# A change to a kernel

A Trainium2 kernel in raw Bass for eight cores. Each change is traced through the code before it is run; then its result is given, and at the end why.

## The inputs

From the reference program:

~~~python
kernel_name = 'mk_recurrent_d1_jaxref_1024_700f85'
~~~

The reference program's inputs, by name, type and shape, before any split over the cores:

~~~text
L0_attn_hidden_states: float32 [16, 2048, 1024]
L0_attn_Wq: float32 [1024, 1024]
L0_attn_Wk: float32 [1024, 1024]
L0_attn_Wv: float32 [1024, 1024]
L0_attn_Wc: float32 [1024, 1024]
L0_attn_terrace_mix: float32 [64]
L0_attn_index_decays: float32 [16, 64]
L0_attn_mega_decays: float32 [16]
L0_ffn_w_gate: int32 [3072, 1024]
L0_ffn_w_up: int32 [3072, 1024]
L0_ffn_w_down: int32 [1024, 3072]
~~~

## The kernel

This version passes the check below. Parts that the changes do not touch are left out, as marked.

~~~python
import numpy as np
import ml_dtypes
import concourse.bass as bass
import concourse.mybir as mybir
from concourse.bass_utils import run_bass_kernel_spmd
F32 = mybir.dt.float32
BF16 = mybir.dt.bfloat16
I32 = mybir.dt.int32
U8 = mybir.dt.uint8
AF = mybir.ActivationFunctionType
ALU = mybir.AluOpType
AXX = mybir.AxisListType.X
bf = ml_dtypes.bfloat16
NB, L, D, H, DH, SEG, R, NCH, FF = 2, 2048, 1024, 16, 64, 64, 32, 16, 3072
EPS_LN = 1e-5
EPS_W = 1e-5
NEG = -1e30
LN2 = 0.6931471805599453
C_TANH = 1.0 / 254.0
C_OUT = 0.5 / 127.0 ** 3
NHC = 24
PERM = [15 - j // 2 if j % 2 == 0 else j // 2 for j in range(16)]
POS = {c: j for j, c in enumerate(PERM)}
UNITS = [(0, 0, "W", 0, 0), (1, 1, "H", 15, 0), (2, 2, "H", 1, 0), (3, 0, "H", 15, 1), (4, 1, "H", 14, 0),
# ... lines 25 to 29 left out
UNIT_AT = {u[0]: u for u in UNITS}
PIECES = [u for u in UNITS if u[2] != "T"]
NPC = len(PIECES)
PIDX = {(k, c, a): x for x, (h, sl, k, c, a) in enumerate(PIECES)}
G_END = (PIDX[("H", 3, 0)] + 1, NPC)
CW = 576
def pcs_table():
    out = []
    for pos in range(16):
        c = PERM[pos]
        for part, k0, k1 in ((0, 0, min(8, c)), (1, 8, c)):
            for g in range(4):
                if k0 + g < k1:
                    out.append((pos, part, g, k0 // 4, (k1 - k0 - g + 3) // 4, k0 + g))
        if c > 0:
            out.append((pos, 2, (c - 1) % 4, (c - 1) // 4, 0, c - 1))
        out.append((pos, 3, c % 4, c // 4, 1, c))
    return out
PCS = pcs_table()
PCS_END = [max(x for x, u in enumerate(PCS) if u[2] == g) for g in range(4)]
E_OFF = {c: 64 * c * (c - 1) for c in range(16)}
E_LEN = 64 * 16 * 15
def piece_span(c, part):
    return (0, min(1024, 128 * c)) if part == 0 else (1024, 128 * c - 1024)
def vw_table():
    out = []
    for m in range(16):
        out.append((1, m, max(16, 2 * m + 1), 7 + m // 2, 9 + m // 2))
    for m in range(8):
        out.append((0, m, 0 if m == 0 else 2 * m + 1, 17 + m // 2, 23 + m // 4))
    return out
VW = vw_table()
NVW = len(VW)
NVB = 8
NWG = 4
SH = 12
HS_PCS = (31, 32, 34, 35)
HS_PCE, HS_W, HS_WE = 4, 5, 6
HS_KVE = (25, 17)
HS_Y = (28, 20)
HS_YE = (29, 21)
class Chain:
    def __init__(self, eng, sem):
        self.eng, self.sem, self.n = eng, sem, 0
        self.at = (sem, 0)
    def did(self, inst, sem=None, count=0):
        if sem is None:
            self.n += 1
            sem, count = self.sem, self.n
        inst.then_inc(sem, 1)
        self.at = (sem, count)
    def ready(self):
        self.after(self.at)
    def after(self, at):
        if at[1] > 0:
            self.eng.wait_ge(*at)
class K:
    def __init__(self):
# ... lines 88 to 91 left out
        names = ["bar", "const", "su_a", "su_v", "su_p", "vself", "aself", "pself",
                 "wv", "wvr", "wst", "wc", "cl", "cs0", "cs1", "cs2", "cs3", "cd0", "cd1", "cd2", "cd3",
                 "st", "mv", "rs", "lnx", "lntr", "lncp", "xns",
                 "qk", "qe", "ke", "kt", "kte", "ve", "sq0", "sq1", "skt0", "skt1", "sv0", "sv1", "sv2",
                 "S", "mx", "ex", "df", "fx", "C", "rt", "ews", "ewt", "ewe", "pcs", "pce", "w", "we",
                 "vw", "kv", "kve", "y", "ye", "yo0", "yo1",
                 "ld0", "ld1", "lt0", "lt1", "lk0", "lk1",
                 "gu", "th", "a", "dn", "wf", "t2", "g", "go0", "go1", "lw0", "lw1", "lw2", "lw3", "wd0", "wd1", "wd2", "wd3", "xb",
                 "fy0", "fy1", "s", "sx", "xo"]
        names += ["wp%d" % i for i in range(8)] + ["wr%d" % i for i in range(8)] + ["lc%d" % i for i in range(4)] + ["pd%d" % i for i in range(4)] + ["x%d" % i for i in range(6)] + ["fx%d" % i for i in range(8)] + ["fg%d" % i for i in range(4)] + ["fo%d" % i for i in range(8)]
        self.sem = {n: nc.alloc_semaphore("s_" + n) for n in names}
    def _declare_io(self):
        nc = self.nc
        t = lambda n, s, d, k: nc.dram_tensor(n, s, d, kind=k).ap()
        ei = "ExternalInput"
        self.x = t("x", [NB, L, D], F32, ei)
        self.wqkT = t("wqkT", [8, 128, 2 * D], F32, ei)
        self.wvT = t("wvT", [128, 8 * D], F32, ei)
# ... lines 110 to 124 left out
        self.c_bd = t("c_bd", [128, 128], F32, ei)
        self.out = t("out", [NB, L, D], F32, "ExternalOutput")
        i = "Internal"
        self.scr_gu = t("scr_gu", [NHC, 128, 2048], BF16, i)
        self.scr_wd = t("scr_wd", [2, 128, NHC, 512], BF16, i)
        self.scr_qk = t("scr_qk", [8, 128, 2 * D], BF16, i)
        self.scr_v = t("scr_v", [128, 8 * D], BF16, i)
        self.xnD = t("xnD", [NB, 4, 128, 8 * 512], BF16, i)
        self.qD = t("qD", [NB, 8, 128, L], BF16, i)
        self.qtD = t("qtD", [NB, 8, 128, L], BF16, i)
        self.kD = t("kD", [NB, 8, 128, L], BF16, i)
        self.ktD = t("ktD", [NB, 8, 128, NCH * 128], BF16, i)
        self.vD = t("vD", [NB, 8, 128, NCH * 128], BF16, i)
        self.yD = t("yD", [NB, 8, 128, L], BF16, i)
        self.gD = t("gD", [NB, L, D], BF16, i)
    def _alloc_sbuf(self):
        nc = self.nc
        A = lambda n, s, d: nc.alloc_sbuf_tensor(n, s, d).ap()
# ... lines 143 to 163 left out
        SIZE = 201472
# ... lines 165 to 168 left out
        def carve(n, dt):
            o = self.at // width[dt]
            self.at += n * width[dt]
            assert self.at <= SIZE, (self.at, SIZE)
            return views[dt][:, o:o + n]
# ... lines 174 to 190 left out
        self.at = 0
        self.xf = [carve(D, F32) for _ in range(8)]
        self.tf = [carve(D, F32) for _ in range(2)]
        self.wc_sb = carve(8 * D, BF16)
# ... lines 195 to 230 left out
        self.kv_sb = [carve(512, BF16) for _ in range(2)]
        self.y_st = [carve(512, BF16) for _ in range(2)]
        assert self.at <= x_at
        self.at = x_at
# ... lines 235 to 242 left out
    def _alloc_psum(self):
        nc = self.nc
        P = lambda n, s, d: nc.alloc_psum_tensor(n, s, d).ap()
        self.ps_s = P("ps_s", [128, 2048], F32)
        self.ps_xy = P("ps_xy", [128, 1024], F32)
        self.ps_pm = P("ps_pm", [128, 1024], F32)
        self.ps_x, self.ps_y = self.ps_xy[:, 0:512], self.ps_xy[:, 512:1024]
        self.ps_p, self.ps_m = self.ps_pm[:, 0:512], self.ps_pm[:, 512:1024]
        self.slot = [self.ps_s[:, 0:1024], self.ps_s[:, 1024:2048]]
        self.ps_mb = self.ps_m.bitcast(BF16)
        self.ps_pb = self.ps_p.bitcast(BF16)
        self.ring = (self.slot[0], self.slot[1], self.ps_p)
    def barrier(self, e, k):
        e.drain().then_inc(self.sem["bar"], 1)
        e.wait_ge(self.sem["bar"], 5 * (k + 1))
# ... lines 258 to 260 left out
            def _(t):
                self.pe_program(t)
            @blk.vector
            def _(v):
                self.dve_program(v)
            @blk.scalar
            def _(s):
                self.act_program(s)
            @blk.gpsimd
            def _(g):
                self.pool_program(g)
            @blk.sync
            def _(sy):
                self.sp_program(sy)
        return self.nc
    def wtile(self, kk):
        return (kk // 2) * 512 + (kk % 2) * 192
    def dup(self, t):
        return t.unsqueeze(2).broadcast_to([128, t.shape[1], 2])
    def pool_program(self, g):
        s = self.sem
        g.memset(self.zero_sb, 0.0).then_inc(s["su_p"], 1)
        g.memset(self.Call, 0.0).then_inc(s["su_p"], 1)
        g.wait_ge(s["x3"], 16)
        for p in range(8):
            if p == 1:
                g.wait_ge(s["x5"], 16)
            g.dma_start(out=self.wqk_sb[p], in_=self.wqkT[p]).then_inc(s["wp%d" % p], 16)
        g.dma_start(out=self.wv_sb, in_=self.wvT).then_inc(s["wv"], 16)
        for b in range(NB):
            if b > 0:
                self.pool_out(g, b - 1)
            g.wait_ge(s["lntr"], NCH * (b + 1))
            for par in range(2):
                g.memset(self.Ews[par], 0.0)
            g.memset(self.Ew, 0.0).then_inc(s["su_p"], 1)
            g.wait_ge(s["su_p"], 3 + b)
            self.barrier(g, 2 * b)
            self.pool_main(g, b)
            self.barrier(g, 2 * b + 1)
        self.pool_out(g, NB - 1)
    def pool_out(self, g, b):
        s = self.sem
        for lc in range(NCH):
            it = b * NCH + lc
            g.wait_ge(s["sx"], it + 1)
            g.wait_ge(s["fx%d" % (lc % 8)], 16 * (2 * b + lc // 8 + 1))
            g.tensor_tensor(out=self.xf[lc % 8], in0=self.tf[lc % 2], in1=self.xf[lc % 8],
                            op=ALU.add).then_inc(s["xo"], 1)
    def pool_gu(self, g, u):
        s = self.sem
        if u >= NWG:
            g.wait_ge(s["gu"], 2 * (u - NWG + 1))
            g.wait_ge(s["cs%d" % (u % NWG)], 16 * (u // NWG))
        g.dma_start(out=self.wgu[u % NWG], in_=self.wguT[u]).then_inc(s["lc%d" % (u % NWG)], 16)
    def pool_wd(self, g, dh):
        s = self.sem
        for q in range(4):
            if dh == 1:
                if q < 3:
                    g.wait_ge(s["wf"], q + 1)
                else:
                    g.wait_ge(s["dn"], 4)
                g.wait_ge(s["cd%d" % q], 16)
            g.dma_start(out=self.wd[:, 3072 * q:3072 * q + 3072].rearrange("p (u m) -> p u m", u=6),
                        in_=self.wdT[6 * q:6 * q + 6, :, 512 * dh:512 * dh + 512].rearrange("u p m -> p u m")
                        ).then_inc(s["pd%d" % q], 16)
    def pool_main(self, g, b):
# ... lines 329 to 333 left out
        for i in range(17):
            n = b * H + i
            for hs in range(32):
                kind, u, part = self.ffn_part(16 * i + hs // 2 - SH)
                if b == 0 and hs % 2 == 0:
                    if kind == "gu" and part == 1 and u + NWG - 1 < NHC:
                        self.pool_gu(g, u + NWG - 1)
                    if kind == "dn" and u == 3 and part == 1:
                        self.pool_wd(g, 1)
                if i < 16 and hs in (20, 22):
                    self.pool_ews(g, b, n, (hs - 20) // 2)
                if i > 0 and hs in (1, 3):
                    self.pool_ews(g, b, n - 1, 2 + hs // 2)
                if i == 16 and hs == 4:
                    g.wait_ge(s["pcs"], 4 * H * (b + 1))
                    g.dma_start(out=self.wc_sb.rearrange("p (c m) -> p c m", c=8),
                                in_=self.wcT).then_inc(s["wc"], 16)
                if i > 0 and hs in (HS_YE[1] + 1, HS_YE[0] + 1):
                    jp = 1 if hs == HS_YE[1] + 1 else 0
                    m = n - 1
                    hh = m % H
                    g.wait_ge(s["ye"], 2 * m + (1 if jp == 1 else 2))
                    for half in range(2):
                        t0 = 1024 * jp + 512 * half
                        g.dma_start(out=self.yD[b, hh // 2, 64 * (hh % 2):64 * (hh % 2) + 64, t0:t0 + 512],
                                    in_=self.y_st[jp][64 * half:64 * half + 64, :]).then_inc(s["yo%d" % jp], 16)
                self.pool_ffn(g, b, i, hs)
    def ewt_at(self, n, q):
        return 768 * (q + 4 * (n % 2) if q < 2 else q)
    def pool_ews(self, g, b, n, q):
        s = self.sem
        gq = 4 * n + q
        g.wait_ge(s["rt"], 2 * n + q // 2 + 1)
        if gq - 2 >= 4 * b * H:
            g.wait_ge(s["ewt"], gq - 1)
        g.tensor_tensor(
            out=self.Ews[q % 2].rearrange("p (c m) -> p c m", c=4)[:, :, 64:256],
            in0=self.Ew[:, 1024 * q:1024 * q + 1024].rearrange("p (c m) -> p c m", c=4)[:, :, 64:256],
            in1=self.rt[q // 2][:, 4 * (q % 2):4 * (q % 2) + 4].unsqueeze(2).broadcast_to([128, 4, 192]),
            op=ALU.mult).then_inc(s["ews"], 1)
    def pool_ffn(self, g, b, i, hs):
        s = self.sem
        o = self.dn_done(i, hs)
        if o is None:
            return
        blk = o // 8
        O = 32 * b + o
        tc, dh = o % 4, (o % 8) // 4
        t0 = 512 * blk + 128 * tc
        g.wait_ge(s["g"], O + 1)
        g.dma_start(out=self.gD[b, t0:t0 + 128, 512 * dh:512 * dh + 512],
                    in_=self.g_st[o % 2]).then_inc(s["go%d" % (o % 2)], 16)
    def ffn_part(self, p):
        if p < 0 or p >= 256:
            return ("no", 0, 0)
        blk, G, q = p // 64, (p // 16 % 4) * 4 + p % 16 // 4, p % 4
        if G < 12:
            return ("gu", blk * NHC + 2 * G + q // 2, q % 2)
        return ("dn", blk * 8 + 2 * (G - 12) + q // 2, q % 2)
    def dn_done(self, i, hs):
        kind, u, part = self.ffn_part(i * 16 + hs // 2 - 1 - SH)
        return u if hs % 2 == 0 and kind == "dn" and part == 1 else None
    def sp_program(self, sy):
        s = self.sem
        for dst, src in ((self.id_sb, self.c_id), (self.tmr_sb, self.tm_row)):
            sy.dma_start(out=dst, in_=src).then_inc(s["const"], 16)
        for lc in range(6):
            self.sp_x(sy, 0, lc)
        for b in range(NB):
            if b == 0:
                self.sp_late(sy)
                self.sp_xn(sy, 0, 0)
            else:
                self.sp_out(sy, b - 1)
                sy.dma_start(out=self.wv_sb, in_=self.scr_v).then_inc(s["wvr"], 16)
                for p in range(4, 8):
                    self.sp_wqk(sy, p)
            for p in range(16):
                half, w = p // 8, 16 * b + p
                j = p % 2
                cols = slice(1024 * half, 1024 * half + 1024)
                sy.wait_ge(s["qe"], w + 1)
                sy.dma_start(out=self.qD[b, p % 8][:, cols], in_=self.q_st[j]).then_inc(s["sq%d" % j], 16)
                sy.dma_start(out=self.qtD[b, p % 8][:, cols], in_=self.qt_st[j]).then_inc(s["sq%d" % j], 16)
                sy.wait_ge(s["ke"], w + 1)
                sy.dma_start(out=self.kD[b, p % 8][:, cols], in_=self.k_st[j]).then_inc(s["sq%d" % j], 16)
                if p > 0:
                    self.sp_kt(sy, b, p - 1)
                if p in (1, 5, 9):
                    self.sp_xn(sy, b, (p + 3) // 4)
# ... lines 424 to 429 left out
            for lc in range(NCH):
# ... lines 431 to 436 left out
                if lc == 3:
                    if b > 0:
                        for k in range(4):
                            sy.wait_ge(s["fo%d" % k], 32 * b)
                    sy.wait_ge(s["sq0"], 48 * (8 * b + 5))
                    self.sp_heads(sy, b, 0)
# ... lines 443 to 452 left out
            self.barrier(sy, 2 * b + 1)
        self.sp_out(sy, NB - 1)
        for k in range(8):
            sy.wait_ge(s["fo%d" % k], 32 * NB)
    def sp_late(self, sy):
        s = self.sem
        for dst, src in ((self.half_sb, self.c_half), (self.hm_sb, self.c_hm), (self.hu_sb, self.c_hu),
                         (self.wm0_sb, self.c_wm0), (self.wm_sb, self.c_wm), (self.tw_col, self.tm_col),
                         (self.idc_sb, self.idec_c), (self.idr_sb, self.idec_r),
                         (self.mdr_sb, self.mdec_r), (self.pw_sb, self.c_pw), (self.bd_sb, self.c_bd)):
            sy.dma_start(out=dst, in_=src).then_inc(s["cl"], 16)
    def sp_wqk(self, sy, p):
        sy.dma_start(out=self.wqk_sb[p], in_=self.scr_qk[p]).then_inc(self.sem["wr%d" % p], 16)
    def sp_x(self, sy, b, lc):
        s = self.sem
        sy.dma_start(out=self.xin[lc % 6],
                     in_=self.x[b, lc * 128:lc * 128 + 128, :]).then_inc(s["x%d" % (lc % 6)], 16)
    def x_count(self, b, lc):
        return b * len(range(lc % 6, NCH, 6)) + lc // 6 + 1
    def sp_xf(self, sy, b, u):
        s = self.sem
        lc = self.out_chunk(u)
        if u >= 8:
            sy.wait_ge(s["fo%d" % (u % 8)], 16 * (2 * b + u // 8))
        sy.dma_start(out=self.xf[u % 8], in_=self.x[b, lc * 128:lc * 128 + 128, :]).then_inc(s["fx%d" % (u % 8)], 16)
    def sp_gf(self, sy, b, u):
        s = self.sem
        lc = self.out_chunk(u)
        if u >= 4:
            sy.wait_ge(s["sx"], b * NCH + u - 3)
        if u == 4:
            for j in range(2):
                sy.wait_ge(s["go%d" % j], 16 * 16 * (b + 1))
        sy.dma_start(out=self.gf[u % 4], in_=self.gD[b, lc * 128:lc * 128 + 128, :]).then_inc(s["fg%d" % (u % 4)], 16)
    def out_chunk(self, u):
        return (u + 8) % 16
    def sp_yf(self, sy, b, k):
        s = self.sem
        q = (k + 2) % 4
        if k >= 2:
            sy.wait_ge(s["s"], b * NCH + 4 * (k - 1))
        if k == 2:
            sy.wait_ge(s["yo0"], 32 * (b + 1) * H)
        sy.dma_start(out=self.yf[k % 2].rearrange("p (c m) -> p c m", c=8),
                     in_=self.yD[b].rearrange("c p m -> p c m")[:, :, 512 * q:512 * q + 512]
                     ).then_inc(s["fy%d" % (k % 2)], 16)
    def sp_ostore(self, sy, b, u):
        s = self.sem
        lc = self.out_chunk(u)
        sy.wait_ge(s["xo"], b * NCH + u + 1)
        sy.dma_start(out=self.out[b, lc * 128:lc * 128 + 128, :], in_=self.xf[u % 8]).then_inc(s["fo%d" % (u % 8)], 16)
    def sp_out(self, sy, b):
        s = self.sem
        nxt = b + 1 if b + 1 < NB else None
        for u in range(4, 8):
            self.sp_xf(sy, b, u)
        for u in range(NCH):
            if u > 0:
                self.sp_ostore(sy, b, u - 1)
            if 4 <= u + 3 < NCH:
                self.sp_gf(sy, b, u + 3)
            if u in (4, 8):
                self.sp_yf(sy, b, u // 4 + 1)
            if 8 <= u + 5 < NCH:
                self.sp_xf(sy, b, u + 5)
            if nxt is not None:
                if u >= 9 and u % 2 == 1:
                    self.sp_wqk(sy, u // 2 - 4)
                if u == 11:
                    self.sp_xn(sy, nxt, 0)
        self.sp_ostore(sy, b, NCH - 1)
    def v_count(self, b, n, j):
        return b * len(range(j, NCH, 3)) + len(range(j, n, 3))
    def sp_xn(self, sy, b, q):
        s = self.sem
        sy.wait_ge(s["lncp"], b * NCH + 4 * q + 4)
        sy.dma_start(out=self.xnD[b, q].rearrange("p (c m) -> p c m", c=8),
                     in_=self.xn.rearrange("p (c m) -> p c m", c=8)[:, :, 512 * q:512 * q + 512]
                     ).then_inc(s["xns"], 16)
    def sp_kt(self, sy, b, p):
        s = self.sem
        sy.wait_ge(s["kte"], 16 * b + p + 1)
        cols = slice(1024 * (p // 8), 1024 * (p // 8) + 1024)
        sy.dma_start(out=self.ktD[b, p % 8][:, cols], in_=self.kt_st[p % 2]).then_inc(s["skt%d" % (p % 2)], 16)
    def sp_main(self, sy, b):
        s = self.sem
# ... lines 539 to 542 left out
        for i in range(17):
# ... lines 544 to 547 left out
            for c in range(NCH):
# ... lines 549 to 560 left out
                if i == 16 and c == 2:
                    sy.wait_ge(s["S"], NPC * H * (b + 1))
                    for lc in range(4):
                        self.sp_xf(sy, b, lc)
                if i == 16 and c == 3 and b + 1 < NB:
                    sy.wait_ge(s["gu"], 2 * 4 * NHC * (b + 1))
                    for lc in range(6):
# ... lines 568 to 578 left out
    def sp_cast(self, sy, kind, u, part):
        s = self.sem
        if kind == "gu" and part == 1 and u < NHC:
            sy.wait_ge(s["lc%d" % (u % NWG)], 16 * (u // NWG + 1))
            sy.dma_start(out=self.scr_gu[u], in_=self.wgu[u % NWG]).then_inc(s["cs%d" % (u % NWG)], 16)
            if 4 <= u < 8:
                self.sp_wds(sy, u - 4, 0)
        if kind == "dn" and part == 0 and 4 <= u < 8:
            self.sp_wds(sy, u - 4, 1)
    def sp_wds(self, sy, q, dh):
        s = self.sem
        sy.wait_ge(s["pd%d" % q], 16 * (dh + 1))
        sy.dma_start(out=self.scr_wd[dh, :, 6 * q:6 * q + 6, :],
                     in_=self.wd[:, 3072 * q:3072 * q + 3072].rearrange("p (u m) -> p u m", u=6)
                     ).then_inc(s["cd%d" % q], 16)
    def sp_heads(self, sy, b, i):
        s = self.sem
        n = b * H + i
        j = i % 2
        if i >= 2:
            sy.wait_ge(s["S"], NPC * (n - 1))
        p, r0 = i // 2, 64 * (i % 2)
        for half in range(2):
            sy.dma_start(out=self.qd[j][64 * half:64 * half + 64, :],
                         in_=self.qD[b, p, r0:r0 + 64, :]).then_inc(s["ld%d" % j], 16)
            sy.dma_start(out=self.kd[j][64 * half:64 * half + 64, :],
                         in_=self.kD[b, p, r0:r0 + 64, :]).then_inc(s["ld%d" % j], 16)
    def sp_qt(self, sy, b, i):
# ... lines 607 to 610 left out
        if i >= 2:
            sy.wait_ge(s["y"], 2 * (n - 1))
        for half in range(2):
            sy.dma_start(out=self.qtd[j][64 * half:64 * half + 64, :],
                         in_=self.qtD[b, p, r0:r0 + 64, :]).then_inc(s["lt%d" % j], 16)
        if i % 2 == 0:
# ... lines 617 to 620 left out
    def sp_gu(self, sy, b, u):
        s = self.sem
        U = 4 * NHC * b + u
        if U >= NWG:
            sy.wait_ge(s["gu"], 2 * (U - NWG + 1))
        if NHC <= U < NHC + NWG:
            sy.wait_ge(s["cs%d" % (U % NWG)], 16 * (NHC // NWG))
        sy.dma_start(out=self.wgu[U % NWG], in_=self.scr_gu[u % NHC]).then_inc(s["lw%d" % (U % NWG)], 16)
    def sp_block(self, sy, b, blk, after=None):
        s = self.sem
        if after is not None:
            sy.wait_ge(s["gu"], 2 * (4 * NHC * b + after + 1))
        sy.dma_start(out=self.xb, in_=self.xnD[b, blk]).then_inc(s["xb"], 16)
        if blk == 0 and b > 0:
            self.sp_wd(sy, b, 0, 0)
    def sp_wd(self, sy, b, blk, dh):
        s = self.sem
        B = 4 * b + blk
        for q in range(4):
            if dh == 0:
                if blk > 0 and q == 0:
                    sy.wait_ge(s["dn"], 8 * B)
            elif q < 3:
                sy.wait_ge(s["wf"], 3 * B + q + 1)
            else:
                sy.wait_ge(s["dn"], 8 * B + 4)
            if B == 1 and dh == 0:
                sy.wait_ge(s["cd%d" % q], 32)
            sy.dma_start(out=self.wd[:, 3072 * q:3072 * q + 3072].rearrange("p (u m) -> p u m", u=6),
                         in_=self.scr_wd[dh, :, 6 * q:6 * q + 6, :]).then_inc(s["wd%d" % q], 16)
    def act_program(self, a):
        s = self.sem
        ch = Chain(a, s["aself"])
        self.act_setup(a)
        for b in range(NB):
            for lc in range(8):
                self.act_xt(a, b, lc)
            self.act_proj(a, b)
            self.barrier(a, 2 * b)
            self.act_main(a, b)
            self.barrier(a, 2 * b + 1)
    def act_xt(self, a, b, lc):
        s = self.sem
        it = b * NCH + lc
        q = lc // 4
        if lc % 4 == 0:
            a.wait_ge(s["mv"], 4 * b + q + 1)
            a.activation(out=self.rstd[q % 2], in_=self.rstd[q % 2], func=AF.Sqrt).then_inc(s["rs"], 1)
        a.wait_ge(s["st"], 4 * b + q + 1)
        if it >= 2:
            a.wait_ge(s["lntr"], it - 1)
        a.activation(out=self.xt[lc % 2], in_=self.xin[lc % 6], func=AF.Identity,
                     scale=self.rstd[q % 2][:, lc % 4:lc % 4 + 1],
                     bias=self.nmr[q % 2][:, lc % 4:lc % 4 + 1]).then_inc(s["lnx"], 1)
        if 1 <= lc < 11:
            a.wait_ge(s["lnx"], it)
            a.dma_start(out=self.xin[(lc + 5) % 6],
                        in_=self.x[b, (lc + 5) * 128:(lc + 5) * 128 + 128, :]).then_inc(s["x%d" % ((lc + 5) % 6)], 16)
    def act_setup(self, a):
        s = self.sem
        a.wait_ge(s["const"], 16 * 2)
        a.activation(out=self.omt, in_=self.tmr_sb, func=AF.Sigmoid, scale=-1.0).then_inc(s["su_a"], 1)
    def act_decays(self, a):
        s = self.sem
        a.wait_ge(s["cl"], 16 * 11)
        a.activation(out=self.tw_col, in_=self.tw_col, func=AF.Sigmoid)
        a.activation(out=self.eid1, in_=self.idc_sb, func=AF.Exp)
        a.activation(out=self.idr_sb, in_=self.idr_sb, func=AF.Exp).then_inc(s["su_a"], 1)
        a.wait_ge(s["su_v"], 1)
        a.activation(out=self.mega, in_=self.lnm, func=AF.Exp).then_inc(s["su_a"], 1)
    def act_tpow(self, a, h):
        s = self.sem
        if h >= 2:
            a.wait_ge(s["su_v"], h)
        a.activation(out=self.tpow[h % 2], in_=self.pw_sb, func=AF.Exp,
                     scale=self.lnm[:, h:h + 1]).then_inc(s["su_a"], 1)
    def act_proj(self, a, b):
        s = self.sem
        for p in range(16):
            j, w = p % 2, 16 * b + p
            if p < 8:
                self.act_xt(a, b, 8 + p)
            a.wait_ge(s["qk"], 48 * b + 2 * p + 2)
            if p >= 2:
                a.wait_ge(s["sq%d" % j], 48 * (w // 2))
            a.activation(out=self.k_st[j], in_=self.unit(b, 2 * p + 1), func=AF.Copy).then_inc(s["ke"], 1)
            if p > 0:
                self.act_kt(a, b, p - 1)
        for lc in range(NCH):
            a.wait_ge(s["qk"], 48 * b + 33 + lc)
            if lc >= 3:
                a.wait_ge(s["sv%d" % (lc % 3)], 16 * self.v_count(b, lc, lc % 3))
            a.activation(out=self.v_st[lc % 3], in_=self.unit(b, 32 + lc), func=AF.Copy).then_inc(s["ve"], 1)
            if lc == 0:
                self.act_kt(a, b, 15)
            if b == 0:
                if lc == 0:
                    self.act_decays(a)
                self.act_tpow(a, lc)
    def act_kt(self, a, b, p):
        s = self.sem
        j, w = p % 2, 16 * b + p
        a.wait_ge(s["kt"], w + 1)
        if p >= 2:
            a.wait_ge(s["skt%d" % j], 16 * (w // 2))
        a.activation(out=self.kt_st[j], in_=self.ps_mb, func=AF.Copy).then_inc(s["kte"], 1)
    def unit(self, b, gi):
        return (self.slot[0], self.slot[1], self.ps_xy)[(gi + (0 if b == 0 else NCH)) % 3]
    def out_unit(self, lc):
        return (self.slot[0], self.slot[1], self.ps_xy)[lc % 3]
    def act_main(self, a, b):
        s = self.sem
        a.wait_ge(s["su_p"], 3 + b)
        for i in range(17):
            n = b * H + i
            for hs in range(32):
                self.act_ffn(a, b, i, hs)
                if i < 16 and hs in (16, 30):
                    self.act_factor(a, n, hs // 30)
                if i > 0:
                    self.act_second(a, n - 1, hs)
                if hs not in UNIT_AT:
                    continue
                h, sl, kind, c, part = UNIT_AT[hs]
                if kind == "T":
                    if c < 2 and i < 16:
                        self.act_ewt(a, n, c)
                    if c >= 2 and i > 0:
                        self.act_ewt(a, n - 1, c)
                elif i < 16:
                    if kind == "W":
                        self.act_window(a, n, c, sl)
                    else:
                        self.act_piece(a, n, c, part, sl)
    def act_window(self, a, n, q, sl):
        s = self.sem
        hp = n % 2
# ... lines 758 to 768 left out
    def act_piece(self, a, n, c, part, sl):
        s = self.sem
        hp, j = n % 2, 16 * part + POS[c]
        m0, w = piece_span(c, part)
        e0 = E_OFF[c] + m0
        a.wait_ge(s["mx"], NPC * n + PIDX[("H", c, part)] + 1)
        a.activation(out=self.E[:, e0:e0 + w], in_=self.ring[sl][:, 0:w], func=AF.Exp,
                     bias=self.nm[hp][:, j:j + 1], accum_out=self.acc[hp][:, j:j + 1]).then_inc(s["ex"], 1)
    def act_factor(self, a, n, g):
        s = self.sem
        a.wait_ge(s["df"], 2 * n + g + 1)
        if n > 0:
            a.wait_ge(s["C"], 2 * (n - 1) + g + 1)
        a.activation(out=self.f[g], in_=self.diff[g], func=AF.Exp).then_inc(s["fx"], 1)
    def act_ewt(self, a, n, q):
        s = self.sem
        a.wait_ge(s["ewt"], 4 * n + q + 1)
        k = 2 * (n - 1) if q < 2 else 2 * n
        if k > 0:
            a.wait_ge(s["y"], k)
        o = self.ewt_at(n, q)
        a.activation(out=self.EwT[:, o:o + 768], in_=self.ps_pb[:, 0:768],
                     func=AF.Copy).then_inc(s["ewe"], 1)
    def act_second(self, a, m, hs):
        s = self.sem
        if hs == HS_PCE:
            a.wait_ge(s["pcs"], 4 * m + 4)
            if m > 0:
                a.wait_ge(s["w"], m)
            a.activation(out=self.pcs_sb, in_=self.ps_m, func=AF.Copy).then_inc(s["pce"], 1)
        if hs == HS_WE:
            a.wait_ge(s["w"], m + 1)
            if m > 0:
                a.wait_ge(s["vw"], NVW * m)
            a.activation(out=self.w2.rearrange("p (k t) -> p k t", t=2), in_=self.dup(self.ps_m),
                         func=AF.Copy).then_inc(s["we"], 1)
        for jp, end in ((1, 16), (0, 24)):
            if hs == HS_KVE[jp]:
                k = 2 * m + (1 if jp == 1 else 2)
                a.wait_ge(s["kv"], NVW * m + end)
                if m > 0:
                    a.wait_ge(s["y"], k - 2)
                a.activation(out=self.kv_sb[jp], in_=self.ps_m, func=AF.Copy).then_inc(s["kve"], 1)
        for jp in range(2):
            if hs == HS_YE[jp]:
                k = 2 * m + (1 if jp == 1 else 2)
                a.wait_ge(s["y"], k)
                if m > 0:
                    a.wait_ge(s["yo%d" % jp], 32 * m)
                a.activation(out=self.y_st[jp], in_=self.ps_m, func=AF.Copy).then_inc(s["ye"], 1)
    def act_ffn(self, a, b, i, hs):
        s = self.sem
        if hs % 2 == 0:
            kind, u, part = self.ffn_part(16 * i + hs // 2 - SH)
            if kind == "gu" and part == 1:
                U = 4 * NHC * b + u
                a.wait_ge(s["gu"], 2 * U + 1)
                if U >= 2:
                    a.wait_ge(s["a"], 2 * (U - 2) + 1)
                a.activation(out=self.th[U % 2], in_=self.ps_x, func=AF.Tanh, scale=C_TANH).then_inc(s["th"], 1)
        o = self.dn_done(i, hs)
        if o is not None:
            O = 32 * b + o
            a.wait_ge(s["dn"], O + 1)
            if O > 0:
                a.wait_ge(s["g"], O)
            a.activation(out=self.t2, in_=(self.ps_x if o % 2 == 0 else self.ps_y), func=AF.Tanh,
                         scale=0.5 * C_OUT).then_inc(s["t2"], 1)
    def dve_program(self, v):
        ch = Chain(v, self.sem["vself"])
        for b in range(NB):
# ... lines 840 to 845 left out
                    self.dve_xn(v, ch, b, lc - 4)
                self.dve_rstd(v, ch, b, 1)
                for lc in range(4, 8):
                    self.dve_xn(v, ch, b, lc)
                for lc in range(8, 12):
                    self.dve_stats(v, ch, b, lc)
                self.dve_rstd(v, ch, b, 2)
            else:
                for lc in range(2):
                    self.dve_stats(v, ch, b, lc)
                nst = 2
                for lc in range(NCH):
                    self.dve_out(v, ch, b - 1, lc)
                    if lc >= 3 and lc % 2 == 1:
                        self.dve_xn(v, ch, b, lc // 2 - 1)
                    if nst < 12 and lc in (0, 1, 2, 4, 6, 8, 9, 10, 12, 14):
                        self.dve_stats(v, ch, b, nst)
                        if nst % 4 == 3:
                            self.dve_rstd(v, ch, b, nst // 4)
                        nst += 1
                self.dve_xn(v, ch, b, 7)
            self.dve_proj(v, ch, b)
            self.barrier(v, 2 * b)
            self.dve_main(v, ch, b)
            self.barrier(v, 2 * b + 1)
        for lc in range(NCH):
            self.dve_out(v, ch, NB - 1, lc)
    def dve_decays(self, v, ch):
        s = self.sem
        def op(inst):
            ch.did(inst)
            ch.ready()
# ... lines 878 to 897 left out
    def dve_T4(self, v, ch, h):
        s = self.sem
        v.wait_ge(s["su_a"], 4 + h)
        ch.did(v.tensor_tensor(out=self.tnrm.rearrange("p (j r) -> p j r", j=4),
                               in0=self.bd_sb.rearrange("p (j r) -> p j r", j=4),
                               in1=self.norm[:, 32 * h:32 * h + 32].unsqueeze(1).broadcast_to([128, 4, 32]),
                               op=ALU.mult))
        ch.ready()
        ch.did(v.tensor_tensor(out=self.T4[:, 128 * h:128 * h + 128], in0=self.tpow[h % 2], in1=self.tnrm,
                               op=ALU.mult), s["su_v"], 2 + h)
        ch.ready()
    def dve_stats(self, v, ch, b, lc):
        s = self.sem
        k, q = lc % 4, lc // 4
        mv = self.mv[q % 2]
        v.wait_ge(s["x%d" % (lc % 6)], 16 * self.x_count(b, lc))
        bn = self.bn[:, 12 * k:12 * k + 12]
        ch.ready()
        ch.did(v.bn_stats(out=bn[:, 0:6], in_=self.xin[lc % 6][:, 0:512]))
        ch.did(v.bn_stats(out=bn[:, 6:12], in_=self.xin[lc % 6][:, 512:1024]))
        ch.ready()
        ch.did(v.bn_aggr(out=mv[:, 2 * k:2 * k + 2], in_=bn))
    def dve_rstd(self, v, ch, b, q):
        s = self.sem
        mvv = self.mv[q % 2].rearrange("p (k t) -> p k t", t=2)
        if 4 * b + q >= 2:
            v.wait_ge(s["lnx"], 16 * b + 4 * q - 4)
        ch.ready()
        ch.did(v.tensor_scalar_add(out=self.rstd[q % 2].unsqueeze(2), in0=mvv[:, :, 1:2], scalar1=EPS_LN),
               s["mv"], 4 * b + q + 1)
        v.wait_ge(s["rs"], 4 * b + q + 1)
        ch.did(v.reciprocal(out=self.rstd[q % 2], in_=self.rstd[q % 2]))
        ch.ready()
        ch.did(v.scalar_tensor_tensor(out=self.nmr[q % 2].unsqueeze(2), in0=mvv[:, :, 0:1], scalar=-1.0,
                                      in1=self.rstd[q % 2].unsqueeze(2), op0=ALU.mult, op1=ALU.mult),
               s["st"], 4 * b + q + 1)
    def ln_bank(self, lc):
        return self.ps_mb if lc < 8 and lc % 2 == 1 else self.ps_pb
    def dve_xn(self, v, ch, b, lc):
        s = self.sem
        it = b * NCH + lc
        xnv = self.xn.rearrange("p (c m) -> p c m", c=8)
        v.wait_ge(s["lntr"], it + 1)
        if b > 0 and lc == 0:
            v.wait_ge(s["xns"], 64 * b)
        ch.did(v.tensor_copy(out=xnv[:, :, lc * 128:lc * 128 + 128],
                             in_=self.ln_bank(lc).rearrange("p (c m) -> p c m", c=8)), s["lncp"], it + 1)
# ... lines 945 to 1011 left out
    def dve_window(self, v, ch, n, q, sl):
        s = self.sem
        x = PIDX[("W", q, 0)]
        v.wait_ge(s["S"], NPC * n + x + 1)
        ps = self.ring[sl].rearrange("p (k m) -> p k m", k=2)[:, :, 0:384].rearrange("p k (j m) -> p k j m", j=2)
        ch.did(v.tensor_reduce(out=self.nm[n % 2][:, 32 + 4 * q:36 + 4 * q].rearrange("p (k j) -> p k j", k=2),
                               in_=ps, axis=AXX, op=ALU.max, negate=True), s["mx"], NPC * n + x + 1)
        self.at_max = ch.at
    def dve_piece(self, v, ch, n, c, part, sl):
        s = self.sem
        x = PIDX[("H", c, part)]
        j = 16 * part + POS[c]
        m0, w = piece_span(c, part)
        v.wait_ge(s["S"], NPC * n + x + 1)
        ch.did(v.tensor_reduce(out=self.nm[n % 2][:, j:j + 1], in_=self.ring[sl][:, 0:w], axis=AXX, op=ALU.max,
                               negate=True), s["mx"], NPC * n + x + 1)
        self.at_max = ch.at
    def group(self, t, g, k):
        return t.rearrange("p (t j) -> p t j", j=16)[:, 0:k, 8 * g:8 * g + 8]
    def dve_nmin(self, v, ch, n, g):
        ch.after(self.at_max)
        ch.did(v.tensor_reduce(out=self.nmin, in_=self.group(self.nm[n % 2], g, 3).rearrange("p t j -> p j t"),
                               axis=AXX, op=ALU.min))
        self.at_nmin = ch.at
    def dve_diff(self, v, ch, n, g):
        s = self.sem
        ch.after(self.at_nmin)
        if n > 0:
            v.wait_ge(s["fx"], 2 * (n - 1) + g + 1)
        ch.did(v.tensor_tensor(out=self.diff[g].rearrange("p (t j) -> p t j", t=3),
                               in0=self.nmin.unsqueeze(1).broadcast_to([128, 3, 8]),
                               in1=self.group(self.nm[n % 2], g, 3), op=ALU.subtract), s["df"], 2 * n + g + 1)
    def dve_facc(self, v, ch, n, g):
        s = self.sem
        v.wait_ge(s["fx"], 2 * n + g + 1)
        v.wait_ge(s["ex"], NPC * n + G_END[g])
        ch.did(v.tensor_tensor(out=self.facc.rearrange("p (t j) -> p t j", t=3),
                               in0=self.f[g].rearrange("p (t j) -> p t j", t=3),
                               in1=self.group(self.acc[n % 2], g, 3), op=ALU.mult))
        self.at_facc = ch.at
    def dve_Z(self, v, ch, n, g):
        ch.after(self.at_facc)
        ch.did(v.reduce_sum(out=self.acc[n % 2][:, 48 + 8 * g:56 + 8 * g],
                            in_=self.facc.rearrange("p (t j) -> p j t", t=3), axis=AXX))
        self.at_Z = ch.at
    def dve_rr(self, v, ch, n, g):
        ch.after(self.at_Z)
        ch.did(v.reciprocal(out=self.rr.rearrange("p (t j) -> p t j", t=2),
                            in_=self.acc[n % 2].rearrange("p (t j) -> p t j", t=4)[:, 2:4, 8 * g:8 * g + 8]))
        self.at_rr = ch.at
    def dve_rt(self, v, ch, n, g):
        s = self.sem
        ch.after(self.at_rr)
        if n > 0:
            v.wait_ge(s["ews"], 4 * (n - 1) + 2 * g + 2)
        ch.did(v.tensor_scalar_mul(out=self.rt[g], in0=self.rr[:, 0:8], scalar1=self.tw_col), s["rt"], 2 * n + g + 1)
    def dve_fr(self, v, ch, n, g):
        ch.after(self.at_rr)
        ch.did(v.tensor_tensor(out=self.fr.rearrange("p (t j) -> p t j", t=3),
                               in0=self.f[g].rearrange("p (t j) -> p t j", t=3),
                               in1=self.rr[:, 8:16].unsqueeze(1).broadcast_to([128, 3, 8]), op=ALU.mult))
        self.at_fr = ch.at
# ... lines 1074 to 1089 left out
    def dve_vw(self, v, ch, m, hs):
        s = self.sem
        p = (m % H) // 2
        vo = 64 * (m % 2)
        for k, (jp, M, lo, at, on_pe) in enumerate(VW):
            if at != hs:
                continue
# ... lines 1097 to 1101 left out
            if n >= NVB:
                v.wait_ge(s["kv"], n - NVB + 1)
            nr = 16 * jp + 16 - lo
            w = self.w2.rearrange("p (k r t) -> p k r t", k=16, t=2)[:, M, lo:lo + nr, :]
            vv = self.v[p % 2][:, 128 * M + vo:128 * M + vo + 64].rearrange("p (e t) -> p e t", t=2)
            ch.did(v.tensor_tensor(out=self.vwb[n % NVB][:, (lo - 16 * jp) * 64:1024]
                                   .rearrange("p (r e t) -> p r e t", e=32, t=2),
                                   in0=w.unsqueeze(2).broadcast_to([128, nr, 32, 2]),
                                   in1=vv.unsqueeze(1).broadcast_to([128, nr, 32, 2]), op=ALU.mult),
                   s["vw"], n + 1)
    def dve_ffn(self, v, ch, b, i, hs):
        s = self.sem
        p = i * 16 + hs // 2 - SH
        if hs % 2 == 1:
            kind, u, part = self.ffn_part(p)
            if kind == "gu" and part == 1:
                U = 4 * NHC * b + u
# ... lines 1119 to 1122 left out
        if hs % 2 == 0:
            kind, u, part = self.ffn_part(p - 1)
            if kind == "gu" and part == 1:
                U = 4 * NHC * b + u
# ... lines 1127 to 1133 left out
        if o is not None:
            O = 32 * b + o
# ... lines 1136 to 1141 left out
    def dve_out(self, v, ch, b, lc):
        s = self.sem
        it = b * NCH + lc
        v.wait_ge(s["s"], it + 1)
        v.wait_ge(s["fg%d" % (lc % 4)], 16 * (4 * b + lc // 4 + 1))
        if lc >= 2:
            v.wait_ge(s["xo"], it - 1)
        ch.did(v.scalar_tensor_tensor(out=self.tf[lc % 2], in0=self.out_unit(lc), scalar=0.5 * C_OUT,
                                      in1=self.gf[lc % 4], op0=ALU.mult, op1=ALU.mult), s["sx"], it + 1)
    def pe_program(self, t):
        s = self.sem
        t.wait_ge(s["const"], 16 * 2)
        for b in range(NB):
            if b == 0:
                for lc in range(8):
# ... lines 1157 to 1167 left out
            self.barrier(t, 2 * b + 1)
        t.wait_ge(s["wc"], 16 * NB)
        for lc in range(NCH):
            self.pe_out(t, NB - 1, lc)
    def pe_ln(self, t, b, lc):
        s = self.sem
        it = b * NCH + lc
        t.wait_ge(s["lnx"], it + 1)
        k = it if lc >= 8 else it - 1
        if lc >= 2 and k > 0:
            t.wait_ge(s["lncp"], k)
        for dc in range(8):
            mm = t.matmul(self.ln_bank(lc)[:, dc * 128:dc * 128 + 128], self.xt[lc % 2][:, dc * 128:dc * 128 + 128],
                          self.id_sb, start=True, stop=True, is_transpose=True)
        mm.then_inc(s["lntr"], 1)
# ... lines 1183 to 1197 left out
    def unit_freed(self, t, b, gi):
        s = self.sem
        if gi < 0:
            if b > 0:
                t.wait_ge(s["sx"], b * NCH + gi + 1)
        elif gi >= 32:
            t.wait_ge(s["ve"], b * NCH + gi - 31)
        elif gi % 2 == 0:
            t.wait_ge(s["qe"], 16 * b + gi // 2 + 1)
        else:
            t.wait_ge(s["ke"], 16 * b + gi // 2 + 1)
    def pe_proj(self, t, b):
        s = self.sem
        for gi in range(48):
            self.unit_freed(t, b, gi - 3)
            ps = self.unit(b, gi)
            if gi < 32:
                w, j = gi // 2, gi % 2
                half, p = w // 8, w % 8
                if j == 0:
                    if p == 0:
                        t.wait_ge(s["lncp"], NCH * b + 8 * half + 8)
                    t.wait_ge(s["%s%d" % (("wp", "wr")[b], p)], 16)
                for dc in range(8):
                    for k in range(2):
                        c0 = dc * L + 1024 * half + 512 * k
                        mm = t.matmul(ps[:, 512 * k:512 * k + 512],
                                      self.wqk_sb[p][:, D * j + 128 * dc:D * j + 128 * dc + 128],
# ... lines 1226 to 1245 left out
    def pe_kt(self, t, b, p):
        s = self.sem
        w = 16 * b + p
        t.wait_ge(s["ke"], w + 1)
        if p > 0:
            t.wait_ge(s["kte"], w)
        for c in range(8):
            mm = t.matmul(self.ps_mb[:, c * 128:c * 128 + 128],
                          self.k_st[p % 2][:, 128 * c:128 * c + 128], self.id_sb,
                          start=True, stop=True, is_transpose=True)
        mm.then_inc(s["kt"], 1)
# ... lines 1257 to 1289 left out
        before = [u for u in UNITS[:x] if u[1] == sl]
# ... lines 1291 to 1336 left out
    def pe_pcs(self, t, n, q):
        s = self.sem
        t.wait_ge(s["C"], 2 * n + q // 2 + 1)
        if q == 0:
            if n % H > 0:
                t.wait_ge(s["ye"], 2 * n)
            t.matmul(self.ps_m, self.zero_sb, self.T4[:, 0:512], start=True, stop=False)
        for x, (pos, part, g, o, nk, kb) in enumerate(PCS):
# ... lines 1345 to 1380 left out
    def pe_second(self, t, b, m, hs):
# ... lines 1382 to 1385 left out
        if hs == HS_W:
# ... lines 1387 to 1390 left out
            mm.then_inc(s["w"], 1)
        for k, (jp, M, lo, at, on_pe) in enumerate(VW):
            if on_pe != hs:
                continue
# ... lines 1395 to 1398 left out
            if k == 16:
                t.wait_ge(s["ye"], 2 * m + 1)
            t.wait_ge(s["vw"], n + 1)
            kt = self.kt[p % 2][:, 128 * M + vo:128 * M + vo + 64]
            b0 = 16 * jp
            if lo < b0 + 8:
                mm = t.matmul(self.ps_m[0:64, 64 * (lo - b0):512], kt, self.vwb[n % NVB][:, 64 * (lo - b0):512],
                              start=M == 0, stop=M == 8 * jp + 3)
            l1 = max(lo, b0 + 8)
            mm = t.matmul(self.ps_m[64:128, 64 * (l1 - b0 - 8):512], kt, self.vwb[n % NVB][:, 64 * (l1 - b0):1024],
                          start=M == 0, stop=M == 8 * jp + 7, tile_position=(0, 64))
            mm.then_inc(s["kv"], 1)
        for jp in range(2):
            if hs == HS_Y[jp]:
                self.pe_y(t, b, m, jp)
    def pe_y(self, t, b, m, jp):
        s = self.sem
        h = m % H
# ... lines 1417 to 1419 left out
        ew = self.EwT
        k = 2 * m + (1 if jp == 1 else 2)
        t.wait_ge(s["kve"], k)
        t.wait_ge(s["ewe"], 4 * m + 4)
        if jp == 1:
            t.wait_ge(s["lt%d" % (m % 2)], 32 * (8 * b + (m % H) // 2 + 1))
        for rr in range(8):
            for half in range(2):
                r = 16 * jp + 8 * half + rr
                rb = 64 * half
                t.matmul(self.ps_m[rb:rb + 64, 64 * rr:64 * rr + 64], self.kv_sb[jp][rb:rb + 64, 64 * rr:64 * rr + 64],
                         self.qtd[m % 2][rb:rb + 64, 64 * r:64 * r + 64], start=rr == 0, stop=False,
                         tile_position=(rb, rb))
        for kk in range(4):
            for half in range(2):
                c = 8 * jp + 4 * half + kk
                o = self.ewt_at(m, POS[c] // 4) + 192 * (POS[c] % 4)
                rb = 64 * half
                if c > 0:
                    t.matmul(self.ps_m[rb:rb + 64, 128 * kk:128 * kk + 64], v[:, 128 * (c - 1) + vo:128 * (c - 1) + vo + 64],
# ... lines 1440 to 1443 left out
    def pe_ffn(self, t, b, i, hs):
        s = self.sem
        kind, u, part = self.ffn_part(16 * i + hs // 2 - SH)
        half = hs % 2
        if kind == "no":
            return
        if kind == "gu":
            U = 4 * NHC * b + u
            uu, blk = u % NHC, u // NHC
            if half == 0:
                if part == 0:
                    if U < NHC:
# ... lines 1456 to 1471 left out
        O = 32 * b + u
# ... lines 1473 to 1508 left out
    half = np.stack([i < 64, i >= 64], axis=1).astype(np.float32)
    return dict(c_id=np.eye(128, dtype=bf), c_half=half, c_hm=c_hm.astype(bf), c_hu=c_hu.astype(bf), c_wm0=c_wm0.astype(bf),
                c_wm=c_wm.astype(bf), c_pw=c_pw, c_bd=below.astype(np.float32))
def _tiles(w):
    n_out, n_in = w.shape
    return np.ascontiguousarray(w.reshape(n_out, n_in // 128, 128).transpose(2, 1, 0))
# ... lines 1515 to 1538 left out
~~~

## The check

Each version is built for the chip and then run in the instruction-level simulator with its race detector on. The run must end, and the outputs must be finite and agree with the reference within bounds. A version can fail by a data race, a semaphore race, a deadlock, NaN or inf, wrong values, a read of memory that it has not written, or a refusal by the build. The simulator fills memory that was never written with NaN and refuses most reads of bytes that still belong to an earlier tile.

## Change 1, to the kernel above

~~~diff
--- before.py
+++ after.py
@@ -285,7 +285,10 @@
         for p in range(8):
             if p == 1:
                 g.wait_ge(s["x5"], 16)
+            if p >= 2:
+                g.wait_ge(s["lnx"], 4 + p)
             g.dma_start(out=self.wqk_sb[p], in_=self.wqkT[p]).then_inc(s["wp%d" % p], 16)
+        g.wait_ge(s["lnx"], NCH)
         g.dma_start(out=self.wv_sb, in_=self.wvT).then_inc(s["wv"], 16)
         for b in range(NB):
             if b > 0:
@@ -348,15 +351,6 @@
                     g.wait_ge(s["pcs"], 4 * H * (b + 1))
                     g.dma_start(out=self.wc_sb.rearrange("p (c m) -> p c m", c=8),
                                 in_=self.wcT).then_inc(s["wc"], 16)
-                if i > 0 and hs in (HS_YE[1] + 1, HS_YE[0] + 1):
-                    jp = 1 if hs == HS_YE[1] + 1 else 0
-                    m = n - 1
-                    hh = m % H
-                    g.wait_ge(s["ye"], 2 * m + (1 if jp == 1 else 2))
-                    for half in range(2):
-                        t0 = 1024 * jp + 512 * half
-                        g.dma_start(out=self.yD[b, hh // 2, 64 * (hh % 2):64 * (hh % 2) + 64, t0:t0 + 512],
-                                    in_=self.y_st[jp][64 * half:64 * half + 64, :]).then_inc(s["yo%d" % jp], 16)
                 self.pool_ffn(g, b, i, hs)
     def ewt_at(self, n, q):
         return 768 * (q + 4 * (n % 2) if q < 2 else q)
@@ -405,6 +399,7 @@
                 self.sp_xn(sy, 0, 0)
             else:
                 self.sp_out(sy, b - 1)
+                sy.wait_ge(s["s"], NCH * b)
                 sy.dma_start(out=self.wv_sb, in_=self.scr_v).then_inc(s["wvr"], 16)
                 for p in range(4, 8):
                     self.sp_wqk(sy, p)
@@ -496,19 +491,12 @@
         sy.dma_start(out=self.yf[k % 2].rearrange("p (c m) -> p c m", c=8),
                      in_=self.yD[b].rearrange("c p m -> p c m")[:, :, 512 * q:512 * q + 512]
                      ).then_inc(s["fy%d" % (k % 2)], 16)
-    def sp_ostore(self, sy, b, u):
-        s = self.sem
-        lc = self.out_chunk(u)
-        sy.wait_ge(s["xo"], b * NCH + u + 1)
-        sy.dma_start(out=self.out[b, lc * 128:lc * 128 + 128, :], in_=self.xf[u % 8]).then_inc(s["fo%d" % (u % 8)], 16)
     def sp_out(self, sy, b):
         s = self.sem
         nxt = b + 1 if b + 1 < NB else None
         for u in range(4, 8):
             self.sp_xf(sy, b, u)
         for u in range(NCH):
-            if u > 0:
-                self.sp_ostore(sy, b, u - 1)
             if 4 <= u + 3 < NCH:
                 self.sp_gf(sy, b, u + 3)
             if u in (4, 8):
@@ -520,7 +508,6 @@
                     self.sp_wqk(sy, u // 2 - 4)
                 if u == 11:
                     self.sp_xn(sy, nxt, 0)
-        self.sp_ostore(sy, b, NCH - 1)
     def v_count(self, b, n, j):
         return b * len(range(j, NCH, 3)) + len(range(j, n, 3))
     def sp_xn(self, sy, b, q):
@@ -653,12 +640,26 @@
         ch = Chain(a, s["aself"])
         self.act_setup(a)
         for b in range(NB):
-            for lc in range(8):
-                self.act_xt(a, b, lc)
+            if b == 0:
+                for lc in range(8):
+                    self.act_xt(a, b, lc)
+            else:
+                for u in range(NCH + 2):
+                    if u < NCH and u % 2 == 0:
+                        self.act_xt(a, b, u // 2)
+                    if u >= 2:
+                        self.act_ostore(a, b - 1, u - 2)
             self.act_proj(a, b)
             self.barrier(a, 2 * b)
             self.act_main(a, b)
             self.barrier(a, 2 * b + 1)
+        for u in range(NCH):
+            self.act_ostore(a, NB - 1, u)
+    def act_ostore(self, a, b, u):
+        s = self.sem
+        lc = self.out_chunk(u)
+        a.wait_ge(s["xo"], b * NCH + u + 1)
+        a.dma_start(out=self.out[b, lc * 128:lc * 128 + 128, :], in_=self.xf[u % 8]).then_inc(s["fo%d" % (u % 8)], 16)
     def act_xt(self, a, b, lc):
         s = self.sem
         it = b * NCH + lc
@@ -739,6 +740,9 @@
                     self.act_factor(a, n, hs // 30)
                 if i > 0:
                     self.act_second(a, n - 1, hs)
+                    for jp in range(2):
+                        if hs == HS_YE[jp] + 1:
+                            self.act_ystore(a, b, n - 1, jp)
                 if hs not in UNIT_AT:
                     continue
                 h, sl, kind, c, part = UNIT_AT[hs]
@@ -816,6 +820,14 @@
                 if m > 0:
                     a.wait_ge(s["yo%d" % jp], 32 * m)
                 a.activation(out=self.y_st[jp], in_=self.ps_m, func=AF.Copy).then_inc(s["ye"], 1)
+    def act_ystore(self, a, b, m, jp):
+        s = self.sem
+        hh = m % H
+        a.wait_ge(s["ye"], 2 * m + (1 if jp == 1 else 2))
+        for half in range(2):
+            t0 = 1024 * jp + 512 * half
+            a.dma_start(out=self.yD[b, hh // 2, 64 * (hh % 2):64 * (hh % 2) + 64, t0:t0 + 512],
+                        in_=self.y_st[jp][64 * half:64 * half + 64, :]).then_inc(s["yo%d" % jp], 16)
     def act_ffn(self, a, b, i, hs):
         s = self.sem
         if hs % 2 == 0:
@@ -858,7 +870,7 @@
                     self.dve_out(v, ch, b - 1, lc)
                     if lc >= 3 and lc % 2 == 1:
                         self.dve_xn(v, ch, b, lc // 2 - 1)
-                    if nst < 12 and lc in (0, 1, 2, 4, 6, 8, 9, 10, 12, 14):
+                    if nst < 12 and lc in (0, 1, 2, 4, 6, 8, 9, 10, 12, 15):
                         self.dve_stats(v, ch, b, nst)
                         if nst % 4 == 3:
                             self.dve_rstd(v, ch, b, nst // 4)
~~~

### Trace

1. Hunks in order.
- `pool_program`: adds `lnx` waits before the `wqk_sb[p]` loads for p >= 2, and one before the `wv_sb` load.
- `pool_main`: removes the `yD` stores (reads `y_st`, waits `ye`, increments `yo0`/`yo1`).
- `sp_program`: adds a wait `s` >= 16b before the `wv_sb` reload.
- `sp_ostore` and its calls in `sp_out` leave SP (waits `xo`, reads `xf`, increments `fo0..7`).
- `act_program`: for b = 1, interleaves `act_xt` 0..7 with `act_ostore`; a tail loop stores the last batch.
- `act_main`: calls `act_ystore` at hs 22 and 30.
- `dve_program`: the tenth interleaved statistics chunk moves from lc 14 to lc 15.

2. Can the new `lnx` waits lock Pool in batch 0?
- p = 0 and 1 load without an `lnx` wait. p = 2..4 need `lnx` 6..8, which `act_xt` 0..7 supply before `act_proj`.
- p = 5 needs 9, from `act_xt(8)` at `act_proj` p = 0, ahead of that trip's `qk` wait.
- p = 6 needs 10, from `act_xt(9)` at p = 1, which follows projection 0 and so needs `wp0` only.
- p = 7 needs 11, from `act_xt(10)` at p = 2, needing `wp1`.
- `wv_sb` needs 16, from `act_xt(15)` at p = 7, which follows projection 6 and so needs `wp6`, already issued.
- `wv` is first needed by units from 32 on, and passes p = 8..15 reuse `wp0..7`. No cycle. ACT is the only incrementer of `lnx`, and it is a strict FIFO.

3. Are the moved `yD` stores still fed and counted?
- `HS_YE = (29, 21)`. ACT copies jp = 1 at hs 21 as `ye` 2m+1 and jp = 0 at hs 29 as 2m+2.
- The stores come at hs 22 and 30 and wait for exactly these values. The wait `a.wait_ge(s["ye"], 2 * m + (1 if jp == 1 else 2))` is kept, so the DMA is not issued on program order alone.
- i = 1..16 gives m = 0..15 in a batch. Each jp adds 32 per m, and the next overwrite of `y_st` waits `yo` >= 32*m. Reader `sp_yf` at k = 2 waits `yo0` >= 32*16*(b+1).
- The operands are 64 partitions of SBUF to DRAM, a plain copy. ACT may issue that by HWDGE; the Trainium skill's DMA page gives plain copies to SP and ACT.

4. Did Pool's removed `ye` wait order anything else?
- The `wc_sb` load at i = 16, hs 4 used to follow `ye` = 30 (m = 14, b = 0). It still waits `pcs` >= 64, and `pe_pcs` for m = 15 first waits `t.wait_ge(s["ye"], 2 * n)` = 30. The order survives through PE.
- `pool_ews` has its own `rt` and `ewt` waits, `pool_gu` has `gu` and `cs`, `pool_wd` has `wf`, `dn` and `cd`, and `pool_ffn` has `g`. The next batch's memsets follow the barrier. Closed.

5. ACT order for b = 1: u=0 xt0; u=2 xt1, store 0; u=3 store 1; u=4 xt2, store 2; u=6 xt3, store 4; u=8 xt4, store 6; u=10 xt5, store 8; u=12 xt6, store 10; u=14 xt7, store 12; u=17 store 15. So xt(k) for k >= 2 now also needs `xo` of chunk 2k-3. Can this meet DVE in a circle?
- Statistics 2..11 now sit at DVE lc 0,1,2,4,6,8,9,10,12,15, and rstd runs at lc 1 (q=0), 8 (q=1) and 15 (q=2).
- xt0 needs rstd 0 at lc 1, and no store precedes xt0 or xt1.
- Statistics 6 (lc 6) need the load in xt1. Statistics 7 (lc 8) need xt2, after store 1.
- xt4 needs rstd 1 at lc 8. It is preceded by store 5, and `dve_out(5)` is earlier than lc 8.
- Statistics 9 (lc 10) need xt4. Statistics 10 (lc 12) need xt5, after store 7. Statistics 11 need xt6, after store 9. All point backwards.

6. What about rstd 2, which waits `rs` from the Sqrt at the head of `act_xt(8)`?
- That Sqrt is in `act_proj`, now after store 15, which needs `xo` 16 and hence `dve_out(15)`. At lc 14 this would be a circle.
- The changed tuple ends in 15, and inside trip 15 `dve_out` comes first, then `dve_xn(6)`, then statistics and rstd. `dve_xn(6)` needs xt6, after store 9. The circle is open.

7. PE's interleaving of `pe_out` and `pe_ln` is left out. Can its order matter?
- `pe_ln(k)` for k >= 2 waits `lncp` for chunk k-1, written by `dve_xn(k-1)` at DVE lc 2k+1, after `dve_out(2k+1)`. So in the passing code it already had to follow `pe_out(2k+1)`.
- The new need reaches back only to chunk 2k-3. For k = 0 and 1 no store is in front. Whatever the unseen order, these edges add nothing later.

8. SP in `sp_out(0)`: `sp_xf(8)` at u = 3 waits store 0; `sp_xf(9)` at u = 4 store 1; `sp_xf(12)` at u = 7 store 4; `sp_xf(14)` at u = 9 store 6; `sp_xf(15)` at u = 10 store 7.
- Store 6 follows xt4, which needs DVE lc 8 and so `gf` 8. That is issued at u = 5, after stores 0 and 1 only.
- `sp_xn` at u = 11 needs `dve_xn(3)` at DVE lc 9. `gf` 9 is issued at u = 6.
- Chunks 12..15 need `yf` 3, issued at u = 8 once `s` reaches 8. No cycle.

9. Could `fo` be met by the wrong increments? Store u+8 needs `xo` u+9, hence `fx`, hence the reload that waited `fo` for store u. One store at a time is in flight per slot. The final `fo` waits at 32*NB count two stores per slot and batch. The tail loop supplies the second batch, and SP's `sp_xf` waits there depend on ACT with nothing pointing back.

10. SP lost its `xo` waits. What does it write early?
- `wqk_sb` 0..3 at u = 9..15 keep `sx` waits: 9 at u = 9, 11 at u = 11, 12 from u = 12 on.
- `wv_sb` and `wqk_sb` 4..7 used to follow `xo` 16; now `sy.wait_ge(s["s"], NCH * b)` covers PE's readers (`yf`, `wc_sb`).
- Which buffers share these bytes is in left-out carve lines. If `gf` or `tf` did, `s` would be too weak; nothing printed shows that.
- Later head loads still wait `fo0..3` >= 32b, which implies those `xo`.

11. Forecast: no circle appears and every moved DMA keeps its wait and count. The riskiest new access is the `wv_sb` reload behind `s` only, closed as far as printed by that added wait. The riskiest new order is rstd 2 against store 15, closed by the move to lc 15. The version should pass, with the hidden overlay as the remaining doubt.

Verdict before the run: it passes the check (chance of passing: 79 in 100).

### Result

The version passed the check. It also gave the right result on a Trainium2 chip.

## Why change 1 passed

A near version failed with a data race:

~~~text
RaceCondition: Single-core race (core 0)
WRITE(pool) without proper synchronization with prior op READ(pool) which is PE instruction #8897, but this WRITE is only synchronized with PE instructions through #8856. The current op is SDMA packets on HWDGE queue of SP (qSPDynamicHW) engines 0,1,2,3,4,5,6,7,8,9,10,11,12,13,14,15 (#403 on engine 0).
Prior Instruction I-10616 :  PE Matmult out=[dt.float32@ps_xy_set:[[1024, 128], [1, 512]]] in=[dt.bfloat16@pool_set+20480:[[100736, 128], [1, 512]], dt.bfloat16@pool_set+33024:[[100736, 128], [1, 128]]] start_tensor_calc=True stop_tensor_calc=False tile_size=(128, 128) tile_position=(0, 0) 
[cut]
~~~

From that version to this one:

~~~diff
--- before.py
+++ after.py
@@ -400,4 +400,5 @@
             else:
                 self.sp_out(sy, b - 1)
+                sy.wait_ge(s["s"], NCH * b)
                 sy.dma_start(out=self.wv_sb, in_=self.scr_v).then_inc(s["wvr"], 16)
                 for p in range(4, 8):
@@ -870,5 +871,5 @@
                     if lc >= 3 and lc % 2 == 1:
                         self.dve_xn(v, ch, b, lc // 2 - 1)
-                    if nst < 12 and lc in (0, 1, 2, 4, 6, 8, 9, 10, 12, 14):
+                    if nst < 12 and lc in (0, 1, 2, 4, 6, 8, 9, 10, 12, 15):
                         self.dve_stats(v, ch, b, nst)
                         if nst % 4 == 3:
~~~

The place most easily broken is the reload of `wv_sb` on SP. Formerly the last `sp_ostore` made SP wait for `xo` 16, which follows DVE's read of the final output unit and so PE's matmuls. Moving the stores to ACT removes that. The last printed `sx` wait in `sp_out(0)` is 12, at u = 12, so chunks 12 to 15 are unordered with later SP loads. The new `sy.wait_ge(s["s"], NCH * b)`, 16 at b = 1, covers them.

The near version lacked that line. The other line that differs, the move from lc 14 to lc 15, adds no wait on SP and so does not bear on this race; it opens the circle of step 6, which the near version's code also had but the printed message does not report. Its message has an SP HWDGE write against a PE read, synchronized through #8856 but not #8897. Element offset 20480 is 40960 bytes: eight `xf` plus two `tf`, hence the start of `wc_sb`. The matmul is therefore an output projection, and its `ps_xy` output fits lc % 3 = 2, likely lc = 14. The DMA's destination is not named; likely it is `wv_sb`, or one of `wqk_sb` 4 to 7 issued after it. The rule, from message and code: a DMA may overwrite matmul operands only after a wait that those matmuls precede.

The trace in hindsight. Step 10 decided it: it found the lost `xo` 16 and the replacement `s` wait. Step 7 is false: "`lncp` for chunk k-1". For lc below 8 `pe_ln` sets `k = it - 1` and waits `lncp` >= it - 1, which covers chunk k-2, copied at DVE lc 2k-1. That still lies after chunk 2k-3, so the conclusion survives. The last point of step 10 is too strong if "those `xo`" means 16: `fo0..3` at 32 stand for stores 0 to 3 and 8 to 11, and so only for `xo` 12. At b = 1 the head loads still follow `xo` 16, because SP has by then waited for `ke` from `act_proj`, which ACT reaches only after the wait of store 15. Steps 7 and 10 rested on left-out lines (PE's interleaving, the carve). The result settles step 10's overlay doubt for the checker, and the chip gave the right result.

To carry over. When DMA stores move from one queue to another, list the waits that leave with them, and check that each later load on the old queue still waits for the last PE read of the bytes it overwrites.
